# A change to a kernel

A Trainium2 kernel in Tile for eight cores. Each change is traced through the code before it is run; then its result is given, and at the end why.

## The inputs

From the reference program:

~~~python
kernel_name = 'mk_sandwich_d1_jaxref_r8_7b5ef3'
~~~

The reference program's inputs, by name, type and shape, before any split over the cores:

~~~text
L0_attn_x: bfloat16 [4, 512, 128]
L0_attn_Wq: bfloat16 [128, 128]
L0_attn_bq: bfloat16 [128]
L0_attn_Wk: bfloat16 [128, 128]
L0_attn_bk: bfloat16 [128]
L0_attn_Wv: bfloat16 [128, 128]
L0_attn_bv: bfloat16 [128]
L0_attn_Wo: bfloat16 [128, 128]
L0_attn_bo: bfloat16 [128]
L0_attn_rel_bias: bfloat16 [32, 16]
L0_attn_W1: bfloat16 [128, 128]
L0_attn_b1: bfloat16 [128]
L0_attn_W2: bfloat16 [128, 128]
L0_attn_b2: bfloat16 [128]
L0_ffn_ln_scale: bfloat16 [128]
L0_ffn_ln_bias: bfloat16 [128]
L0_ffn_gate_w: bfloat16 [8, 128]
L0_ffn_Wg: bfloat16 [8, 128, 256]
L0_ffn_Wu: bfloat16 [8, 128, 256]
L0_ffn_Wd: bfloat16 [8, 256, 128]
L0_ffn_sWg: bfloat16 [128, 256]
L0_ffn_sWu: bfloat16 [128, 256]
L0_ffn_sWd: bfloat16 [256, 128]
~~~

## The kernel

This version passes the check below.

~~~python
import math
import numpy as np
import ml_dtypes
import concourse.bass as bass
from concourse import mybir
from concourse.masks import make_identity
from concourse.libnrt import PhysicalAddress, get_dma_mask_from_physical, logical_to_physical_core_id
AF = mybir.ActivationFunctionType
OP = mybir.AluOpType
AX = mybir.AxisListType
ET = mybir.EngineType
BF = mybir.dt.bfloat16
FH = mybir.dt.float16
F32 = mybir.dt.float32
I32 = mybir.dt.int32
EPS = 1e-5
ZLIM = 1e30
ORDER = [
    0, 1, 20, 22, 30, 29, 2, 23, -12, 21, 25, 26, -12, 19, 27, -12, 31, 33, 3, -12, 28, -12, 24, 4, -12, 34, -12, 5, 75, -12, 32, 47, -12, 6, -11, 48,
    39, 49, 50, 7, 35, 51, 40, 52, 8, 37, 36, 53, 72, -12, 9, 45, 54, 43, 56, 10, 44, 55, 73, -4, 38, 11, -4, 76, 57, 46, 74, 58, 12, 60, -5, 61, 13,
    77, 64, 63, 41, 14, 79, 78, 59, 15, 126, 80, 42, 129, 16, 65, 127, 67, 135, 68, 132, 130, 86, 62, 176, 125, 69, -4, 133, 97, 66, 17, 138, 70, 177,
    144, 136, 81, 98, 141, 99, 100, 139, 147, 174, 91, 122, 102, 153, 142, 92, 103, 150, 175, 71, 93, 108, 145, 104, 101, 106, 88, 94, 128, 90, 131,
    148, 134, 89, 187, 156, 95, 109, 123, 137, 151, 140, 96, 143, 107, 146, 124, 168, 154, 18, 87, 149, 152, 84, 159, 83, 157, 155, 111, 162, 160,
    105, 165, 82, 158, 178, 163, 110, 171, 85, 114, 180, 117, 161, 166, 191, 113, 179, 169, 194, 164, 199, 192, 195, 167, 172, 115, 202, 193, 183,
    112, 200, 205, 184, 208, 203, 170, 118, 173, 116, 197, 181, 206, 211, 182, 254, 119, 209, 214, 255, 198, 217, 212, 256, 220, 120, 185, 257, 215,
    252, 223, 121, 186, 258, 188, 189, 244, 218, 261, 264, 226, 190, 221, 262, 201, 259, 204, 272, 207, 265, 260, 210, 263, 213, 224, 216, 266, 229,
    269, 267, 247, 227, 271, 268, 196, 232, 230, 248, 219, 222, 277, 225, 233, 235, 270, 279, 284, 273, 236, 238, 275, 280, 241, 276, 249, 239, 250,
    285, 278, 251, 228, 274, 242, 231, 286, 234, 253, 287, 245, 281, 288, 237, 240, 282, 243, 289, 246, 283, -6, 294, -5, 295, 340, 290, 339, 296,
    344, 291, 297, 345, 292, 298, 293, 341, 369, 299, 360, 342, 301, 352, 300, 303, 346, 343, 302, 368, 304, 354, 307, 353, 305, 309, 362, 306, 347,
    361, 315, -1, 370, 348, 308, 310, 317, 311, 349, 335, 355, -10, 312, 318, -10, 350, -9, 323, 313, 316, 336, 319, 314, 371, 337, 320, 356, 321,
    322, 351, 324, 357, 338, 383, 325, 384, 363, 388, 385, 326, 397, 327, 390, 386, 389, 396, 328, 358, 329, 403, 391, 398, 372, 404, 330, 374, 411,
    331, 399, 405, 364, 387, 413, 359, 332, 406, 412, 366, 400, 373, 392, 333, 414, 365, 334, 407, 394, 367, 401, 393, 415, 408, 375, 395, 416, 409,
    402, -4, 376, 410, 417, 377, 378, 418, 379, 380, 419, 381, 420, 422, 421, 423, 382, 424,
]
BANK = [
    0, 2, 1, 3, 4, 0, 5, 0, 5, 0, 5, 4, 1, 2, 4, 3, 1, 0, 2, 4, 1, 3, 2, 5, 1, 0, 4, 2, 5, 3, 4, 2, 4, 5, 1, 0, 5, 1, 2, 0, 5, 3, 1, 0, 5, 3, 1, 0, 4,
    3, 2, 4, 1, 5, 0, 5, 3, 5, 4, 3, 1, 4, 5, 3, 0, 1, 5, 0, 0, 1, 1, 4, 2, 4, 5, 2, 4, 5, 5, 1, 3, 3, 2, 0, 0, 5, 2, 4,
]
EARLY = 27
E8 = ("core_a", "core_b", "hbm")
def input_shard_spec():
    return {"L0_attn_x": (None, E8, None), "L0_attn_rel_bias": (None, E8)}
def _bucket_onehot():
    rel = 511 - np.arange(1024)
    n = -rel
    ret = (n < 0).astype(np.int64) * 16
    n = np.abs(n)
    large = 8 + (np.log(np.maximum(n, 1).astype(np.float32) / np.float32(8)) / np.float32(math.log(128 / 8)) * np.float32(8)).astype(np.int32)
    large = np.minimum(large, 15)
    b = ret + np.where(n < 8, n, large)
    oh = np.zeros((4, 32, 1024), np.float32)
    for jj in range(4):
        oh[jj, b[4 * jj:], np.arange(1024 - 4 * jj)] = 1.0
    return oh.reshape(128, 1024).astype(ml_dtypes.bfloat16)
class _Op:
    __slots__ = ("eng", "fn", "cost", "lat", "grp", "last", "deps", "outs", "prio", "t0", "t1", "idx", "sec")
class _Group:
    def __init__(self, pool):
        self.pool, self.bank, self.left, self.ops = pool, None, 0, []
    @property
    def t(self):
        return self.pool.tiles[self.bank]
class _Banks:
    def __init__(self, tiles):
        self.tiles = tiles
        self.free = [0.0] * len(tiles)
        self.busy = [False] * len(tiles)
        self.turn = 0
class _Plan:
    LAT = {"pe": 197, "dve": 155, "act": 165, "pool": 95, "sp": 1780}
    PAIR = {("act", "dve"): 145, ("dve", "act"): 128, ("dve", "dve"): 127, ("pool", "act"): 74, ("pool", "dve"): 70}
    COLD = 5300
    def __init__(self):
        self.ops, self.writer, self.readers = [], {}, {}
        self.sec, self.delta = "", {}
    def add(self, eng, fn, cost, r=(), w=(), grp=None, lat=None, after=()):
        o = _Op()
        o.eng, o.fn, o.cost, o.grp, o.sec = eng, fn, cost, grp, self.sec
        o.lat = self.LAT[eng] if lat is None else lat
        o.deps, o.outs, o.idx, o.t0, o.t1, o.last = {}, [], len(self.ops), None, None, False
        def dep(p, same_ok=False):
            if p is not None and p is not o:
                lat = self.PAIR.get((p.eng, eng), p.lat)
                if same_ok and p.eng == eng:
                    lat = 0
                o.deps[p] = max(o.deps.get(p, 0), lat)
        r, w = list(r), list(w)
        if grp is not None:
            grp.ops.append(o)
            (w if eng == "pe" else r).append(grp)
        for k in r:
            dep(self.writer.get(k))
        for k in w:
            dep(self.writer.get(k), same_ok=True)
            for p in self.readers.get(k, ()):
                dep(p, same_ok=True)
        for p in after:
            dep(p, same_ok=True)
        for k in w:
            self.writer[k] = o
            self.readers[k] = []
        for k in r:
            self.readers.setdefault(k, []).append(o)
        for p in o.deps:
            p.outs.append(o)
        self.ops.append(o)
        return o
    def fixed(self, order, bank, fill):
        groups = {id(o.grp): o.grp for o in self.ops if o.grp is not None}
        for g, b in zip(groups.values(), bank):
            g.bank = b
        out = []
        for i in order:
            if i >= 0:
                out.append(self.ops[i])
            else:
                f = _Op()
                f.eng, f.fn, f.grp, f.idx = "pe", (lambda i=i: fill(128 * (1 + (-i - 1) % 2), (-i - 1) // 2)), None, i
                out.append(f)
        return out
    @staticmethod
    def again(ops):
        seen = set()
        for o in ops:
            if o.grp is not None and id(o.grp) not in seen:
                seen.add(id(o.grp))
                o.grp.pool.turn = (o.grp.pool.turn + 1) % len(o.grp.pool.tiles)
                o.grp.bank = o.grp.pool.turn
            o.fn()
def kernel(tc, ins, outs):
    nc = tc.nc
    out = outs[0]
    V, S, G, T = nc.vector, nc.scalar, nc.gpsimd, nc.tensor
    I = {k.replace("L0_", ""): v[tuple(slice(None) for _ in v.shape)] for k, v in ins.items()}
    oh_d = nc.inline_tensor(_bucket_onehot(), name="bucket_onehot")
    P = _Plan()
    with (
        tc.sbuf_pool(name="const", bufs=1) as cp,
        tc.psum_pool(name="ps", bufs=1) as pp,
    ):
        def C(shape, dt, name):
            return cp.tile(shape, dt, name=name)
        def C2(shape, dt, name):
            return [C(shape, dt, f"{name}_{h}") for h in range(2)]
        def BC(name, n=128):
            return name[:].to_broadcast([128, n])
        SC = PM = _Banks([pp.tile([128, 512], F32, name=f"sc{i}") for i in range(6)])
        pva = [pp.tile([128, 400], F32, name=f"pva{i}") for i in range(2)]
        PT = [C([128, 512], BF, f"pt{i}") for i in range(8)]
        def mm(o, l, r, start=True, stop=True, loose=False):
            if loose:
                T.matmul(o, lhsT=l, rhs=r, start=start, stop=stop, skip_group_check=True)
            else:
                T.matmul(o, lhsT=l, rhs=r, start=start, stop=stop)
        def pe(fn, cost, **k):
            return P.add("pe", fn, cost, **k)
        def dve(fn, cost, **k):
            return P.add("dve", fn, cost, **k)
        def act(fn, cost, **k):
            return P.add("act", fn, cost, **k)
        def pool(fn, cost, **k):
            return P.add("pool", fn, cost, **k)
        def load(key, o, i, cost=379, eng="sp", lat=1780):
            q = nc.sync if eng == "sp" else nc.scalar
            P.add(eng, lambda: q.dma_start(out=o, in_=i), cost, w=[key], lat=lat, after=loads[-1:] if eng == "sp" else ())
            if eng == "sp":
                loads.append(P.ops[-1])
        loads = []
        xf_d = I["attn_x"].rearrange("b t h -> (b t) h")
        x = C2([128, 128], BF, "x")
        wq, wk, wv = (C([128, 128], BF, n) for n in ("wq", "wk", "wv"))
        w1, w2, wo = (C([128, 128], BF, n) for n in ("w1", "w2", "wo"))
        cols = {n: C([128, 1], BF, n.replace("_", "")) for n in ("attn_bo", "attn_b1", "attn_b2", "ffn_ln_scale", "ffn_ln_bias")}
        rb = C([128, 2], BF, "rb")
        m4 = C([128, 4], F32, "m4")
        rbd = C([128, 2, 4], BF, "rbd")
        oh = C([128, 1024], BF, "oh")
        gw = C([8, 128], BF, "gw")
        wg = C([128, 9, 256], BF, "wg")
        wu = C([128, 9, 256], BF, "wu")
        wd = C([128, 9, 2, 128], BF, "wd")
        def lcol(n, **k):
            load(n, cols[n][:], I[n].unsqueeze(1), **k)
        bqv = C([128, 384], BF, "bqv")
        def lbc(key, o, n):
            load(key, o, bass.AP(I[n].tensor, I[n].offset, [[0, 128], [1, 128]]))
        load("x0", x[0][:], xf_d[0:128, :])
        load("wq", wq[:], I["attn_Wq"][:, :], cost=740, lat=1920, eng="act")
        load("wk", wk[:], I["attn_Wk"][:, :], cost=721)
        lbc("bq", bqv[:, 0:128], "attn_bq")
        lbc("bk", bqv[:, 256:384], "attn_bk")
        load("rb", rb[:], bass.AP(I["attn_rel_bias"].tensor, I["attn_rel_bias"].offset, [[0, 4], [2, 32], [1, 2]]), cost=554)
        load("oh", oh[:], oh_d[:, :], lat=2340)
        load("wv", wv[:], I["attn_Wv"][:, :], lat=2160)
        lbc("bv", bqv[:, 128:256], "attn_bv")
        load("x1", x[1][:], xf_d[128:256, :])
        load("w1", w1[:], I["attn_W1"][:, :])
        load("w2", w2[:], I["attn_W2"][:, :])
        load("wo", wo[:], I["attn_Wo"][:, :])
        for n in ("attn_bo", "attn_b1", "attn_b2", "ffn_ln_scale", "ffn_ln_bias"):
            lcol(n)
        load("gw", gw[:], I["ffn_gate_w"][:, :])
        act(lambda: S.preload_act_table(AF.Exp), 1283, w=["table"])
        ident = C([128, 128], BF, "ident")
        identf = C([128, 128], F32, "identf")
        identh = C([128, 128], FH, "identh")
        sel = C([128, 512], BF, "sel")
        m16 = C([128, 16], F32, "m16")
        mk = C([128, 16, 128], FH, "mk")
        cc = C([128, 256], FH, "cc")
        nhalf = C([128, 2], F32, "nhalf")
        zer = C([128, 400], BF, "zer")
        ones = C([128, 1], FH, "ones")
        va = C2([128, 4, 4, 9], FH, "va")
        cmat = cc[:, 0:128]
        pool(lambda: make_identity(nc, ident[:]), 520, w=["ident"])
        pool(lambda: G.memset(nhalf[:], -0.5), 40, w=["nhalf"])
        dve(lambda: V.memset(zer[:], 0.0), 216, w=["zer"])
        dve(lambda: V.memset(va[0][:], 1.0), 157, w=["va0"])
        idv = ident[:].rearrange("p (jj kt d) -> p kt jj d", jj=4, kt=4)
        selv = sel[:].rearrange("p (kt jj r d) -> p kt jj r d", kt=4, jj=4, r=4)
        def mksel():
            for r in range(4):
                V.tensor_copy(out=selv[:, :, :, r, :], in_=idv)
        dve(mksel, 410, r=["ident"], w=["sel"])
        dve(lambda: V.tensor_copy(out=identh[:], in_=ident[:]), 102, r=["ident"], w=["identh"])
        dve(lambda: V.tensor_reduce(out=m16[:], in_=ident[:].rearrange("p (g d) -> p g d", d=8), axis=AX.X, op=OP.add), 202, r=["ident"], w=["m16"])
        dve(lambda: V.tensor_copy(out=identf[:], in_=ident[:]), 130, r=["ident"], w=["identf"])
        dve(lambda: V.tensor_scalar(out=cmat, in0=ident[:], scalar1=-1.0 / 128, scalar2=None, op0=OP.add), 102, r=["ident"], w=["cmat"])
        dve(lambda: V.memset(va[1][:], 1.0), 157, w=["va1"])
        dve(lambda: V.memset(ones[:], 1.0), 10, w=["ones"])
        dve(lambda: V.tensor_copy(out=mk[:, 0:4, :], in_=m16[:, 0:4].unsqueeze(2).to_broadcast([128, 4, 128])), 335, r=["m16"], w=["mk0"])
        for s in range(1, 4):
            pool(lambda s=s: G.tensor_copy(out=mk[:, 4 * s:4 * s + 4, :], in_=m16[:, 4 * s:4 * s + 4].unsqueeze(2).to_broadcast([128, 4, 128])), 550, r=["m16"], w=[f"mk{s}"])
        def rsq(dst, src, r, w, n=1):
            pool(lambda: G.tensor_tensor(out=dst, in0=src, in1=nhalf[:, 0:n], op=OP.pow), 350 + 155 * n, r=[r, "nhalf"], w=[w])
        wkT = C([128, 512], BF, "wkT")
        wqvT = C([128, 256], BF, "wqvT")
        g = _Group(SC)
        for a in range(2):
            g = _Group(SC)
            sl = slice(a * 256, a * 256 + 256)
            pe(lambda g=g, sl=sl: mm(g.t[:, 0:256], wk[:], sel[:, sl]), 135, r=["wk", "sel"], grp=g)
            act(lambda g=g, sl=sl: S.copy(out=wkT[:, sl], in_=g.t[:, 0:256]), 265, w=[f"wkT{a}"], grp=g)
        wp = pva[1]
        pe(lambda: mm(wp[:, 0:128], wq[:], ident[:]), 70, r=["wq", "ident"], w=["wqp"])
        act(lambda: S.copy(out=wqvT[:, 0:128], in_=wp[:, 0:128]), 160, r=["wqp"], w=["wqT"])
        pe(lambda: mm(wp[:, 128:256], wv[:], ident[:]), 70, r=["wv", "ident"], w=["wvp"])
        act(lambda: S.copy(out=wqvT[:, 128:256], in_=wp[:, 128:256]), 160, r=["wvp"], w=["wvT"])
        bkv = bqv[:, 256:384].rearrange("p (jj kt d) -> p kt jj d", jj=4, kt=4)
        bkr = C([128, 4, 4, 4, 8], BF, "bkr")
        for kt in range(4):
            act(lambda kt=kt: S.copy(out=bkr[:, kt], in_=bkv[:, kt].unsqueeze(2).to_broadcast([128, 4, 4, 8])), 200, r=["bk"], w=[f"bkr{kt}"])
        qz = C2([128, 4, 4, 128], FH, "qz")
        kT = C2([128, 512], FH, "kT")
        vT = C2([128, 128], F32, "vT")
        xc = C2([128, 128], FH, "xc")
        xcf = C2([128, 128], F32, "xcf")
        xcT = C2([128, 128], FH, "xcT")
        xnu = C2([128, 256], FH, "xnu")
        sbx = C2([128, 1], F32, "sbx")
        mv = C2([128, 2], F32, "mv")
        bst = C2([128, 6], F32, "bst")
        ve = C2([128, 1], F32, "ve")
        r0 = C2([128, 1], F32, "r0")
        kk = C2([128, 1], F32, "kk")
        qn = C2([128, 128], FH, "qn")
        qT = C2([128, 128], FH, "qT")
        kn = C2([128, 512], FH, "kn")
        vn = C2([128, 128], FH, "vn")
        def pre(h):
            H = str(h)
            xh = x[h][:]
            dve(lambda: V.bn_stats(out=bst[h][:], in_=xh), 202, r=["x" + H], w=["bst" + H])
            dve(lambda: V.bn_aggr(out=mv[h][:], in_=bst[h][:]), 75, r=["bst" + H], w=["mv" + H])
            vop = dve(lambda: V.tensor_scalar(out=ve[h][:], in0=mv[h][:, 1:2], scalar1=EPS, scalar2=None, op0=OP.add), 62, r=["mv" + H], w=["ve" + H])
            dve(lambda: V.tensor_scalar(out=xc[h][:], in0=xh, scalar1=mv[h][:, 0:1], scalar2=None, op0=OP.subtract), 163, r=["x" + H, "mv" + H], w=["xc" + H], after=[vop])
            rsq(r0[h][:], ve[h][:], "ve" + H, "r0" + H)
            g = _Group(PM)
            pe(lambda: mm(g.t[:, 0:128], xc[h][:], identh[:]), 70, r=["xc" + H, "identh"], grp=g)
            dve(lambda: V.tensor_copy(out=xcT[h][:], in_=g.t[:, 0:128]), 198, w=["xcT" + H], grp=g)
            qv = pva[h]
            pe(lambda: mm(qv[:, 0:128], xcT[h][:], wqvT[:, 0:128]), 70, r=["xcT" + H, "wqT"], w=["pv" + H] + (["wqp", "wvp"] if h else []))
            q0, q1 = slice(0, 128), slice(128, 256)
            dve(lambda: V.scalar_tensor_tensor(out=qn[h][:], in0=qv[:, q0], scalar=r0[h][:], in1=bqv[:, q0], op0=OP.mult, op1=OP.add), 263, r=["pv" + H, "r0" + H, "bq"], w=["qn" + H])
            for a in range(2):
                sl = slice(a * 256, a * 256 + 256)
                g1 = _Group(SC)
                pe(lambda g1=g1, sl=sl: mm(g1.t[:, 0:256], xcT[h][:], wkT[:, sl]), 150, r=["xcT" + H, f"wkT{a}"], grp=g1)
                def kb(g1=g1, sl=sl, a=a):
                    V.scalar_tensor_tensor(out=kn[h][:, sl], in0=g1.t[:, 0:256], scalar=r0[h][:], in1=bkr[:, 2 * a:2 * a + 2].rearrange("p a b c d -> p (a b c d)"), op0=OP.mult, op1=OP.add)
                dve(kb, 396, r=["r0" + H, f"bkr{2 * a}", f"bkr{2 * a + 1}"], w=[f"kn{a}" + H], grp=g1)
            dve(lambda: V.transpose(qT[h][:], qn[h][:]), 202, r=["qn" + H], w=["qT" + H])
            for a in range(2):
                sl = slice(a * 256, a * 256 + 256)
                dve(lambda sl=sl: V.transpose(kT[h][:, sl], kn[h][:, sl]), 335, r=[f"kn{a}" + H], w=[f"kT{a}" + H])
            dve(lambda: V.tensor_tensor(out=qz[h][:, 0, :, :], in0=qT[h][:].unsqueeze(1).to_broadcast([128, 4, 128]), in1=mk[:, 0:4, :], op=OP.mult), 335, r=["qT" + H, "mk0"], w=["qz0" + H])
            for s in range(1, 4):
                pool(lambda s=s: G.tensor_tensor(out=qz[h][:, s, :, :], in0=qT[h][:].unsqueeze(1).to_broadcast([128, 4, 128]), in1=mk[:, 4 * s:4 * s + 4, :], op=OP.mult), 1107, r=["qT" + H, f"mk{s}"], w=[f"qz{s}" + H])
            pe(lambda: mm(qv[:, 128:256], xcT[h][:], wqvT[:, 128:256]), 70, r=["xcT" + H, "wvT"], w=["pv" + H])
            dve(lambda: V.scalar_tensor_tensor(out=vn[h][:], in0=qv[:, q1], scalar=r0[h][:], in1=bqv[:, q1], op0=OP.mult, op1=OP.add), 263, r=["pv" + H, "r0" + H, "bv"], w=["vn" + H])
            g2 = _Group(PM)
            pe(lambda: mm(g2.t[:, 0:128], vn[h][:], identh[:]), 70, r=["vn" + H, "identh"], grp=g2)
            dve(lambda: V.transpose(vT[h][:], g2.t[:, 0:128]), 198, w=["vT" + H], grp=g2)
            pool(lambda: G.tensor_copy(out=va[h][:, :, :, 0:8], in_=vT[h][:].rearrange("p (s k d) -> p s k d", s=4, k=4)), 230, r=["vT" + H], w=["va" + H])
            pool(lambda: G.tensor_scalar(out=xcf[h][:], in0=xh, scalar1=mv[h][:, 0:1], scalar2=None, op0=OP.subtract), 574, r=["x" + H, "mv" + H], w=["xcf" + H])
            pool(lambda: G.tensor_scalar(out=xnu[h][:, 0:128], in0=xcf[h][:], scalar1=r0[h][:], scalar2=None, op0=OP.mult), 574, r=["xcf" + H, "r0" + H], w=["xn" + H])
            pool(lambda: G.tensor_scalar(out=kk[h][:], in0=ve[h][:], scalar1=1.0 / (1.0 + EPS), scalar2=None, op0=OP.add), 175, r=["ve" + H], w=["kk" + H])
        chain = {"exp": None, "n": 0}
        def new_pva(h):
            pe(lambda: mm(pva[h][:, 0:1], zer[:, 0:128], zer[:, 0:1], start=True, stop=False, loose=True), 25, r=["zer"], w=[f"pv{h}", f"acc{h}"])
        def attn(h):
            H = str(h)
            first = [(0, 0), (0, 1), (1, 0), (1, 1), (0, 2), (0, 3), (1, 2), (1, 3)]
            for s, kt in first + [(s, kt) for s in (2, 3) for kt in range(4)]:
                g = _Group(SC)
                pe(lambda g=g, s=s, kt=kt: mm(g.t[:], kT[h][:, kt * 128:kt * 128 + 128], qz[h][:, s, :, :].rearrange("p a b -> p (a b)")), 265, r=[f"kT{kt // 2}" + H, f"qz{s}" + H], grp=g)
                n = chain["n"]
                chain["n"] += 1
                pt = PT[n % 8]
                chain["exp"] = act(lambda g=g, pt=pt: S.activation(pt[:], g.t[:], AF.Exp), 478, w=[f"pt{n % 8}"], grp=g,
                                   after=[chain["exp"]] if chain["exp"] else [])
                def pv(s=s, kt=kt, pt=pt):
                    o = pva[h][:, 0:144].rearrange("p (s q d) -> p s q d", s=4, q=4)
                    for qt in range(4):
                        mm(o[:, s, qt, :], pt[:, qt * 128:qt * 128 + 128], va[h][:, s, kt, :], start=False, stop=(kt == 3), loose=True)
                pe(pv, 105, r=[f"pt{n % 8}", "va" + H], w=[f"pv{h}"])
        strip = C([8, 1024], BF, "strip")
        wt = C([128, 2, 516], BF, "wt")
        wt2 = C2([128, 7, 4, 32], BF, "wt2")
        w1s = C([128, 1], F32, "w1s")
        w1c = C([128, 128], FH, "w1c")
        w2T = C([128, 128], FH, "w2T")
        woB = C([128, 256], FH, "woB")
        w21 = C([128, 128], FH, "w21")
        b21 = C([128, 128], F32, "b21")
        sbb = C([128, 1], F32, "sbb")
        gT = C([128, 8], BF, "gT")
        gwT = C([128, 8], F32, "gwT")
        cgb = C([128, 8], F32, "cgb")
        lnsf = C([128, 1], F32, "lnsf")
        def prep_strip():
            dve(lambda: V.tensor_reduce(out=m4[:], in_=m16[:].rearrange("p (a b) -> p a b", b=4), axis=AX.X, op=OP.add), 75, r=["m16"], w=["m4"])
            dve(lambda: V.tensor_tensor(out=rbd[:], in0=rb[:].unsqueeze(2).to_broadcast([128, 2, 4]), in1=m4[:].unsqueeze(1).to_broadcast([128, 2, 4]), op=OP.mult), 75, r=["rb", "m4"], w=["rbd"])
            for a in range(2):
                g = _Group(PM)
                pe(lambda g=g, a=a: mm(g.t[0:8, :], rbd[:].rearrange("p a b -> p (a b)"), oh[:, a * 512:a * 512 + 512]), 270, r=["rbd", "oh"], grp=g)
                (act if a == 0 else dve)(lambda g=g, a=a, cp_=(S.copy, V.tensor_copy)[a]: cp_(out=strip[:, a * 512:a * 512 + 512], in_=g.t[0:8, :]), (478, 598)[a], w=[f"strip{a}"], grp=g)
            for hh in range(2):
                P.sec = "wt"
                src = strip[4 * hh:4 * hh + 4, :]
                d = P.add("sp", lambda hh=hh, src=src: nc.sync.dma_start(out=wt[:, hh, 0:515], in_=bass.AP(src.tensor, src.offset, [src.ap[0], [16, 32], [1, 515]])), 560, r=["strip0", "strip1"], w=[f"wt{hh}"], lat=1960)
                P.sec = "strip"
                for jj in range(4):
                    e, c, q = dve, 185, V
                    def cpy(hh=hh, jj=jj, q=q):
                        src = wt[:, hh, 508 - 4 * jj:515]
                        q.tensor_copy(out=wt2[hh][:, :, jj, :], in_=bass.AP(src.tensor, src.offset, [src.ap[0], [1, 7], [-16, 32]]))
                    e(cpy, c, r=[f"wt{hh}"], w=[f"wt2{hh}{jj}"])
            last = P.ops[-1]
            big = [
                ("wg0", wg[:, 0:8, :], I["ffn_Wg"].rearrange("e h i -> h e i")),
                ("wu0", wu[:, 0:8, :], I["ffn_Wu"].rearrange("e h i -> h e i")),
                ("wd0", wd[:, 0:8, :, :], I["ffn_Wd"].rearrange("e (i c) h -> i e c h", c=2)),
                ("wg8", wg[:, 8, :], I["ffn_sWg"][:, :]),
                ("wu8", wu[:, 8, :], I["ffn_sWu"][:, :]),
                ("wd8", wd[:, 8, :, :], I["ffn_sWd"].rearrange("(i c) h -> i c h", c=2)),
            ]
            loads.append(d)
            for k, o, i in big:
                load(k, o, i)
        def prep_c():
            dve(lambda: V.tensor_reduce(out=w1s[:], in_=w1[:], axis=AX.X, op=OP.add), 202, r=["w1"], w=["w1s"])
            dve(lambda: V.scalar_tensor_tensor(out=w1c[:], in0=w1s[:].to_broadcast([128, 128]), scalar=-1.0 / 128, in1=w1[:], op0=OP.mult, op1=OP.add), 202, r=["w1s", "w1"], w=["w1c"])
            g = _Group(PM)
            pe(lambda g=g: mm(g.t[:, 0:128], w2[:], cmat), 70, r=["w2", "cmat"], grp=g)
            dve(lambda g=g: V.tensor_copy(out=w2T[:], in_=g.t[:, 0:128]), 198, w=["w2T"], grp=g)
            g = _Group(PM)
            def f(g=g):
                mm(g.t[:, 0:128], w1c[:], w2T[:])
                mm(g.t[:, 128:256], BC(cols["attn_b1"]), w2T[:], stop=False)
                mm(g.t[:, 128:256], BC(cols["attn_b2"]), cmat, start=False)
            pe(f, 190, r=["w1c", "w2T", "attn_b1", "attn_b2", "cmat"], grp=g)
            dve(lambda g=g: V.tensor_tensor(out=cc[:, 128:256], in0=g.t[:, 0:128], in1=cmat, op=OP.add), 202, r=["cmat"], w=["cc"], grp=g)
            dve(lambda g=g: V.tensor_copy(out=w21[:], in_=g.t[:, 0:128]), 198, w=["w21"], grp=g)
            dve(lambda g=g: V.tensor_copy(out=b21[:], in_=g.t[:, 128:256]), 198, w=["b21"], grp=g)
            dve(lambda: V.tensor_tensor_reduce(out=sq[:], in0=b21[:], in1=b21[:], scale=(1.0 + EPS) / 128, scalar=0.0, op0=OP.mult, op1=OP.add, accum_out=sbb[:]), 210, r=["b21"], w=["sbb"])
            g = _Group(PM)
            pe(lambda g=g: mm(g.t[:, 0:256], wo[:], cc[:]), 135, r=["wo", "cc", "cmat"], grp=g)
            dve(lambda g=g: V.tensor_copy(out=woB[:], in_=g.t[:, 0:256]), 331, w=["woB"], grp=g)
            g = _Group(PM)
            pe(lambda g=g: mm(g.t[:, 0:8], gw[:], ident[0:8, 0:8]), 60, r=["gw", "ident"], grp=g)
            dve(lambda g=g: V.tensor_copy(out=gT[:], in_=g.t[:, 0:8]), 70, w=["gT"], grp=g)
            pool(lambda: G.tensor_copy(out=lnsf[:], in_=cols["ffn_ln_scale"][:]), 124, r=["ffn_ln_scale"], w=["lnsf"])
            pool(lambda: G.tensor_scalar(out=gwT[:], in0=gT[:], scalar1=lnsf[:], scalar2=None, op0=OP.mult), 274, r=["gT", "lnsf"], w=["gwT"])
            g = _Group(PM)
            pe(lambda g=g: mm(g.t[:, 0:8], BC(cols["ffn_ln_bias"]), gT[:]), 30, r=["ffn_ln_bias", "gT"], grp=g)
            dve(lambda g=g: V.tensor_copy(out=cgb[:], in_=g.t[:, 0:8]), 73, w=["cgb"], grp=g)
        bs = C2([128, 128], FH, "bs")
        bsT = C2([128, 128], FH, "bsT")
        bias = {}
        sq = C([128, 128], F32, "sq")
        def bias_out(h):
            H = str(h)
            g = _Group(PM)
            def f():
                mm(g.t[:, 0:1], zer[:, 0:128], zer[:, 0:1], start=True, stop=False, loose=True)
                o = g.t[:, 0:128].rearrange("p (b hh qt d) -> p hh qt b d", b=2, hh=2, qt=4)
                vv = va[h][:, :, :, 0:8].rearrange("p (b hh) kt d -> p hh kt b d", b=2)
                for hh in range(2):
                    for dl in range(-3, 4):
                        k0, n = max(0, dl), 4 - abs(dl)
                        st = wt2[hh][:, dl + 3, :, :].rearrange("p a b -> p (a b)")
                        mm(o[:, hh, k0 - dl:k0 - dl + n, :, :], st, vv[:, hh, k0:k0 + n, :, :], start=False, loose=True)
            pe(f, 390, r=["zer", "va" + H] + [f"wt2{a}{b}" for a in range(2) for b in range(4)], grp=g)
            dve(lambda: V.tensor_copy(out=bs[h][:], in_=g.t[:, 0:128]), 198, w=["bs" + H], grp=g)
            dve(lambda: V.transpose(bsT[h][:], bs[h][:]), 202, r=["bs" + H], w=["bsT" + H])
            g2 = _Group(PM)
            pe(lambda: mm(g2.t[:, 0:128], xcT[h][:], w21[:]), 70, r=["xcT" + H, "w21"], grp=g2)
            dve(lambda: V.scalar_tensor_tensor(out=xnu[h][:, 128:256], in0=g2.t[:, 0:128], scalar=r0[h][:], in1=xnu[h][:, 0:128], op0=OP.mult, op1=OP.add), 263, r=["r0" + H, "xn" + H], w=["u1" + H], grp=g2)
            dve(lambda: V.tensor_tensor_reduce(out=sq[:], in0=b21[:], in1=xcf[h][:], scale=2.0 / 128, scalar=0.0, op0=OP.mult, op1=OP.add, accum_out=sbx[h][:]), 210, r=["b21", "xcf" + H], w=["sbx" + H])
            def f2():
                mm(pva[h][:, 144:400], BC(cols["attn_bo"]), cc[:], start=False, stop=False, loose=True)
                mm(pva[h][:, 144:400], identh[:], xnu[h][:], start=False, stop=False, loose=True)
                mm(pva[h][:, 144:400], bsT[h][:], woB[:], start=False, stop=False, loose=True)
            bias[h] = [pe(f2, 400, r=["attn_bo", "cc", "cmat", "identh", "xn" + H, "u1" + H, "bsT" + H, "woB"], w=["acc" + H])]
        t32 = {n: C2([128, 128], F32, n) for n in ("y", "x1c", "x1T", "x1", "fm")}
        t1 = {n: C2([128, 1], F32, n) for n in ("vz", "rec", "sww", "swb", "swx", "t1", "r1", "ssy", "r2", "dxy", "r4", "r4b", "ss4", "ss4b", "nm", "se", "e12", "dn", "rd", "ve5", "nm5", "r5")}
        t2 = {n: C2([128, 2], F32, n) for n in ("mv5",)}
        t8 = {n: C2([128, 8], F32, n) for n in ("lg", "m8", "th", "de", "ex", "em", "w8")}
        bst5 = C2([128, 6], F32, "bst5")
        bsz, bsw = (C([128, 6], F32, n) for n in ("bsz", "bsw"))
        mvz, mvw = (C([128, 2], F32, n) for n in ("mvz", "mvw"))
        sqa = C([128, 128], F32, "sqa")
        x1h = C2([128, 128], FH, "x1h")
        dg = C2([128, 128], FH, "dg")
        rz = C2([128, 16, 1], F32, "rz")
        at = C2([128, 128], FH, "at")
        aT = C2([128, 128], FH, "aT")
        xfT = C2([128, 128], FH, "xfT")
        yo = C2([128, 128], BF, "yo")
        land = [nc.dram_tensor(f"land{h}", [2, 512, 128], BF) for h in range(2)]
        zc = C([128, 2], F32, "zc")
        zj = C([128, 16], F32, "zj")
        def post(h):
            H = str(h)
            A = {k: v[h] for d in (t32, t1, t2, t8) for k, v in d.items()}
            pv = pva[h][:, 0:144].rearrange("p (g d) -> p g d", d=9)
            K = lambda *n: [a + H for a in n]
            dve(lambda: V.reciprocal(out=rz[h][:], in_=pv[:, :, 8:9]), 165, r=K("pv", "acc"), w=K("rz"))
            dve(lambda: V.tensor_tensor(out=at[h][:].rearrange("p (g d) -> p g d", d=8), in0=pv[:, :, 0:8], in1=rz[h][:].to_broadcast([128, 16, 8]), op=OP.mult), 202, r=K("pv", "acc", "rz"), w=K("at"))
            dve(lambda: V.transpose(aT[h][:], at[h][:]), 202, r=K("at"), w=K("aT"))
            pe(lambda: mm(pva[h][:, 144:400], aT[h][:], woB[:], start=False, stop=True, loose=True), 150, r=K("aT") + ["woB"], w=K("acc"))
            z, w = pva[h][:, 144:272], pva[h][:, 272:400]
            def ttr(a, b, scale, o):
                return lambda: V.tensor_tensor_reduce(out=sq[:], in0=a, in1=b, scale=scale, scalar=0.0, op0=OP.mult, op1=OP.add, accum_out=o)
            def axb(o, x, a, b, r, wk):
                return dve(lambda: V.scalar_tensor_tensor(out=A[o][:], in0=x, scalar=a, in1=b, op0=OP.mult, op1=OP.add), 130, r=r, w=[wk])
            if h:
                act(lambda: S.activation(sqa[:], z, AF.Square, scale=(1.0 / 128) ** 0.5, accum_out=A["vz"][:]), 251, r=K("acc"), w=K("vz", "bk"))
            else:
                dve(lambda: V.bn_stats(out=bsz[:], in_=z), 198, r=K("acc"), w=["bsz"])
                dve(lambda: V.bn_aggr(out=mvz[:], in_=bsz[:]), 75, r=["bsz"], w=["mvz"])
            vz, kz = (A["vz"][:], "vz1") if h else (mvz[:, 1:2], "mvz")
            rsq(A["r1"][:], vz, kz, "r1" + H)
            if h:
                act(lambda: S.activation(sqa[:], w, AF.Square, scale=((1.0 + EPS) / 128) ** 0.5, accum_out=A["sww"][:]), 251, r=K("acc"), w=K("sww", "bk"))
            else:
                dve(lambda: V.bn_stats(out=bsw[:], in_=w), 198, r=K("acc"), w=["bsw"])
                dve(lambda: V.bn_aggr(out=mvw[:], in_=bsw[:]), 75, r=["bsw"], w=["mvw"])
                dve(lambda: V.tensor_scalar(out=A["sww"][:], in0=mvw[:, 1:2], scalar1=1.0 + EPS, scalar2=None, op0=OP.mult), 62, r=["mvw"], w=K("sww"))
            dve(ttr(w, b21[:], 2.0 * (1.0 + EPS) / 128, A["swb"][:]), 210, r=K("acc", "bk") + ["b21"], w=K("swb"))
            dve(lambda: V.reciprocal(out=A["rec"][:], in_=vz), 75, r=[kz], w=K("rec"))
            axb("t1", A["sww"][:], A["rec"][:], sbb[:], K("sww", "rec") + ["sbb"], "t1" + H)
            axb("ssy", A["swb"][:], A["r1"][:], A["t1"][:], K("swb", "r1", "t1"), "ssy" + H)
            rsq(A["r2"][:], A["ssy"][:], "ssy" + H, "r2" + H)
            dve(ttr(w, xcf[h][:], 2.0 / 128, A["swx"][:]), 210, r=K("acc", "xcf", "bk"), w=K("swx"))
            axb("dxy", A["swx"][:], A["r1"][:], sbx[h][:], K("swx", "r1", "sbx"), "dxy" + H)
            dve(lambda: V.scalar_tensor_tensor(out=A["y"][:], in0=w, scalar=A["r1"][:], in1=b21[:], op0=OP.mult, op1=OP.add), 263, r=K("acc", "r1", "bk") + ["b21"], w=K("y"))
            dve(lambda: V.tensor_tensor_reduce(out=zj[:], in0=pv[:, :, 8], in1=rz[h][:, :, 0], scale=1.0, scalar=0.0, op0=OP.add, op1=OP.max, accum_out=zc[:, h:h + 1]), 90, r=K("pv", "acc", "rz", "bk"), w=["zc" + H])
            axb("ss4", A["dxy"][:], A["r2"][:], kk[h][:], K("dxy", "r2", "kk"), "ss4" + H)
            rsq(A["r4"][:], A["ss4"][:], "ss4" + H, "r4" + H)
            dve(lambda: V.tensor_scalar(out=A["ss4b"][:], in0=A["ss4"][:], scalar1=1.0 + EPS, scalar2=-EPS, op0=OP.mult, op1=OP.add), 62, r=K("ss4"), w=K("ss4b"))
            rsq(A["r4b"][:], A["ss4b"][:], "ss4b" + H, "r4b" + H)
            dve(lambda: V.scalar_tensor_tensor(out=A["x1c"][:], in0=A["y"][:], scalar=A["r2"][:], in1=xcf[h][:], op0=OP.mult, op1=OP.add), 263, r=K("y", "r2", "xcf"), w=K("x1c"))
            ev1, cv1 = (dve, V.tensor_copy) if h == 0 else (act, S.copy)
            ev1(lambda: cv1(out=x1h[h][:], in_=A["x1c"][:]), 200 if h else 135, r=K("x1c"), w=K("x1h"))
            g = _Group(PM)
            pe(lambda: T.transpose(g.t[:, 0:128], A["x1c"][:], identf[:]), 200, r=K("x1c") + ["identf"], grp=g)
            ev1(lambda: cv1(out=A["x1T"][:], in_=g.t[:, 0:128]), 158 if h else 198, w=K("x1T"), grp=g)
            dve(lambda: V.tensor_scalar(out=dg[h][:], in0=identh[:], scalar1=A["r4"][:], scalar2=None, op0=OP.mult), 163, r=K("r4") + ["identh"], w=K("dg"))
            g1 = _Group(PM)
            pe(lambda: mm(g1.t[:, 0:128], x1h[h][:], dg[h][:]), 70, r=K("x1h", "dg"), grp=g1)
            ev1(lambda: cv1(out=xfT[h][:], in_=g1.t[:, 0:128]), 158 if h else 198, w=K("xfT"), grp=g1)
            pool(lambda: G.tensor_scalar(out=A["x1"][:], in0=A["x1c"][:], scalar1=mv[h][:, 0:1], scalar2=None, op0=OP.add), 574, r=K("x1c", "mv"), w=K("x1"))
            g2 = _Group(PM)
            pe(lambda: mm(g2.t[:, 0:8], A["x1T"][:], gwT[:]), 265, r=K("x1T") + ["gwT"], grp=g2)
            dve(lambda: V.scalar_tensor_tensor(out=A["lg"][:], in0=g2.t[:, 0:8], scalar=A["r4b"][:], in1=cgb[:], op0=OP.mult, op1=OP.add), 138, r=K("r4b") + ["cgb"], w=K("lg"), grp=g2)
            dve(lambda: V.max(out=A["m8"][:], in_=A["lg"][:]), 77, r=K("lg"), w=K("m8"))
            if h == 0:
                pool(lambda: G.tensor_scalar(out=A["nm"][:], in0=A["m8"][:, 0:1], scalar1=-1.0, scalar2=None, op0=OP.mult), 175, r=K("m8"), w=K("nm"))
                chain["exp0"] = act(lambda: S.activation(A["ex"][:], A["lg"][:], AF.Exp, bias=A["nm"][:], accum_out=A["se"][:]), 286, r=K("lg", "nm"), w=K("ex"), lat=50)
            else:
                pool(lambda: G.tensor_scalar(out=A["nm"][:], in0=A["m8"][:, 0:1], scalar1=-0.5, scalar2=None, op0=OP.mult), 175, r=K("m8"), w=K("nm"))
                act(lambda: S.activation(A["th"][:], A["lg"][:], AF.Tanh, bias=A["nm"][:], scale=0.5), 193, r=K("lg", "nm"), w=K("th"), after=[table])
                dve(lambda: V.tensor_scalar(out=A["de"][:], in0=A["th"][:], scalar1=-1.0, scalar2=1.0, op0=OP.mult, op1=OP.add), 73, r=K("th"), w=K("de"))
                dve(lambda: V.reciprocal(out=A["de"][:], in_=A["de"][:]), 119, r=K("de"), w=K("de"))
                dve(lambda: V.scalar_tensor_tensor(out=A["ex"][:], in0=A["th"][:], scalar=1.0, in1=A["de"][:], op0=OP.add, op1=OP.mult, accum_out=A["se"][:]), 77, r=K("th", "de"), w=K("ex"))
            dve(lambda: V.scalar_tensor_tensor(out=A["em"][:], in0=A["lg"][:], scalar=A["m8"][:, 1:2], in1=A["ex"][:], op0=OP.is_ge, op1=OP.mult, accum_out=A["e12"][:]), 138, r=K("lg", "m8", "ex"), w=K("em"))
            dve(lambda: V.scalar_tensor_tensor(out=A["dn"][:], in0=A["se"][:], scalar=EPS, in1=A["e12"][:], op0=OP.mult, op1=OP.add), 70, r=K("em", "ex"), w=K("dn"))
            dve(lambda: V.reciprocal(out=A["rd"][:], in_=A["dn"][:]), 75, r=K("dn"), w=K("rd"))
            pool(lambda: G.tensor_scalar(out=A["w8"][:], in0=A["em"][:], scalar1=A["rd"][:], scalar2=None, op0=OP.mult), 274, r=K("em", "rd"), w=K("w8"))
        sil = [C([128, 512], BF, f"sil{i}") for i in range(3)]
        hsb = [C([128, 2, 256], BF, f"hs{i}") for i in range(5)]
        te = C2([128, 8, 128], BF, "te")
        silu = {"last": None}
        def moe(h):
            H = str(h)
            K = lambda *n: [a + H for a in n]
            A = {k: v[h] for d in (t32, t1, t2, t8) for k, v in d.items()}
            f = pva[h][:, 0:128]
            for pr in (4, 0, 1, 2, 3):
                es = [e for e in (2 * pr, 2 * pr + 1) if e < 9]
                k = len(es)
                hs, sl = hsb[pr], sil[pr % 3]
                gg, gu = _Group(SC), _Group(SC)
                def half(g, wx, es=es):
                    def f():
                        for i, e in enumerate(es):
                            v = wx[:, e, :].rearrange("p (i c) -> p c i", c=2)
                            for c in range(2):
                                o = i * 256 + c * 128
                                mm(g.t[:, o:o + 128], v[:, c, :], xfT[h][:])
                    return f
                pe(half(gg, wg), 140 * k, r=K("xfT") + (["wg8"] if k == 1 else ["wg0"]), grp=gg)
                pe(half(gu, wu), 140 * k, r=K("xfT") + (["wu8"] if k == 1 else ["wu0"]), grp=gu)
                silu["last"] = act(lambda g=gg, sl=sl, k=k: S.activation(sl[:, 0:256 * k], g.t[:, 0:256 * k], AF.Silu), 50 + 214 * k, w=[f"sil{pr % 3}"], grp=gg,
                                   after=[silu["last"]] if silu["last"] else [table])
                dve(lambda g=gu, sl=sl, hs=hs, k=k: V.tensor_tensor(out=hs[:, 0:k, :].rearrange("p a b -> p (a b)"), in0=sl[:, 0:256 * k], in1=g.t[:, 0:256 * k], op=OP.mult), 68 + 267 * k,
                    r=[f"sil{pr % 3}"], w=[f"hs{pr}"], grp=gu)
                if pr < 4:
                    p = _Group(PM)
                    def down(p=p, hs=hs, es=es):
                        for i, e in enumerate(es):
                            for c in range(2):
                                mm(p.t[:, i * 128:i * 128 + 128], hs[:, i, c * 128:c * 128 + 128], wd[:, e, c, :], start=(c == 0), stop=(c == 1))
                    pe(down, 284, r=[f"hs{pr}", "wd0"], grp=p)
                    if h == 1 and pr % 2:
                        dve(lambda p=p, pr=pr: V.tensor_tensor(out=te[h][:, 2 * pr:2 * pr + 2, :], in0=p.t[:, 0:256].rearrange("p (e d) -> p e d", e=2),
                                                               in1=A["w8"][:, 2 * pr:2 * pr + 2].unsqueeze(2).to_broadcast([128, 2, 128]), op=OP.mult), 335, r=K("w8"), w=[f"te{e}" + H for e in es], grp=p)
                    else:
                        for i, e in enumerate(es):
                            act(lambda p=p, i=i, e=e: S.activation(te[h][:, e, :], p.t[:, i * 128:i * 128 + 128], AF.Copy, scale=A["w8"][:, e:e + 1]), 251, r=K("w8"), w=[f"te{e}" + H], grp=p,
                                after=[chain["exp"]])
                    def comb(es=es):
                        for e in es:
                            mm(f, ident[:], te[h][:, e, :], start=False, loose=True)
                    pe(comb, 150, r=["ident"] + [f"te{e}" + H for e in es], w=K("pv", "acc"))
                else:
                    def last(hs=hs):
                        for c in range(2):
                            mm(f, hs[:, 0, c * 128:c * 128 + 128], wd[:, 8, c, :], start=(c == 0), stop=(c == 1), loose=True)
                    pe(last, 145, r=[f"hs{pr}", "wd8"], w=K("pv", "acc"))
            dve(lambda: V.bn_stats(out=bst5[h][:], in_=f), 198, r=K("pv"), w=K("bst5"))
            dve(lambda: V.bn_aggr(out=A["mv5"][:], in_=bst5[h][:]), 75, r=K("bst5"), w=K("mv5"))
            dve(lambda: V.tensor_scalar(out=A["ve5"][:], in0=A["mv5"][:, 1:2], scalar1=EPS, scalar2=None, op0=OP.add), 62, r=K("mv5"), w=K("ve5"))
            rsq(A["r5"][:], A["ve5"][:], "ve5" + H, "r5" + H)
            dve(lambda: V.tensor_scalar(out=A["nm5"][:], in0=A["mv5"][:, 0:1], scalar1=-1.0, scalar2=None, op0=OP.mult), 62, r=K("mv5"), w=K("nm5"))
            act(lambda: S.activation(A["fm"][:], f, AF.Identity, bias=A["nm5"][:]), 251, r=K("pv", "nm5"), w=K("fm"))
            dve(lambda: V.scalar_tensor_tensor(out=yo[h][:], in0=A["fm"][:], scalar=A["r5"][:], in1=A["x1"][:], op0=OP.mult, op1=OP.add), 263, r=K("fm", "r5", "x1"), w=K("yo"))
        bad = C([128, 1], FH, "bad")
        zm = C([128, 2], F32, "zm")
        flag = C([1, 1], I32, "flag")
        def guard():
            pool(lambda: G.tensor_scalar(out=zm[:], in0=zc[:], scalar1=ZLIM, scalar2=None, op0=OP.is_gt), 180, r=["zc0", "zc1"], w=["zm"])
            pool(lambda: G.tensor_tensor(out=bad[:], in0=zm[:, 0:1], in1=zm[:, 1:2], op=OP.add), 150, r=["zm"], w=["bad"])
            g = _Group(PM)
            pe(lambda: mm(g.t[0:1, 0:1], bad[:], ones[:]), 110, r=["bad", "ones"], grp=g)
            dve(lambda: V.tensor_copy(out=flag[:], in_=g.t[0:1, 0:1]), 70, w=["flag"], grp=g)
        nmb = C([128, 16], BF, "nmb")
        nmn = C([128, 16], BF, "nmn")
        def slow(h):
            new = PM.tiles
            for s in range(4):
                for qt in range(4):
                    p = new[qt % 2]
                    mm(p[:], qz[h][:, s, qt, :], kT[h][:])
                    V.tensor_reduce(out=nmb[:, 4 * s + qt:4 * s + qt + 1], in_=p[:], axis=AX.X, op=OP.max)
            V.tensor_scalar(out=nmn[:], in0=nmb[:], scalar1=-1.0, scalar2=None, op0=OP.mult)
            mm(pva[h][:], zer[:, 0:128], zer[:], start=True, stop=False, loose=True)
            pv = pva[h][:, 0:144].rearrange("p (s q d) -> p s q d", s=4, q=4)
            for s in range(4):
                for kt in range(4):
                    sc, pt = new[kt % 2], PT[kt]
                    for qt in range(4):
                        o = sc[:, qt * 128:qt * 128 + 128]
                        mm(o, kT[h][:, kt * 128:kt * 128 + 128], qz[h][:, s, qt, :], stop=False)
                        mm(o, nmn[:, 4 * s + qt:4 * s + qt + 1].to_broadcast([128, 128]), ident[:], start=False)
                    S.activation(pt[:], sc[:], AF.Exp)
                    for qt in range(4):
                        mm(pv[:, s, qt, :], pt[:, qt * 128:qt * 128 + 128], va[h][:, s, kt, :], start=False, stop=(kt == 3), loose=True)
        def sec(name, fn, *a):
            P.sec, n = name, len(P.ops)
            fn(*a)
            return P.ops[n:]
        sec("pre0", pre, 0)
        sec("strip", prep_strip)
        sec("pre1", pre, 1)
        sec("pva0", new_pva, 0)
        sec("attn0", attn, 0)
        sec("prep", prep_c)
        sec("bias0", bias_out, 0)
        sec("pva1", new_pva, 1)
        sec("attn1", attn, 1)
        sec("bias1", bias_out, 1)
        marks = [sec("post0", post, 0)]
        table = act(lambda: S.preload_act_table(AF.Silu), 1283, after=[chain["exp"], chain["exp0"]])
        marks.append(sec("post1", post, 1))
        sec("guard", guard)
        for h in range(2):
            marks[h] = marks[h] + sec(f"moe{h}", moe, h)
        order = P.fixed(ORDER, BANK, lambda n, b: mm(SC.tiles[b][:, 0:n], zer[:, 0:128], zer[:, 0:n]))
        with tc.manual_schedule(engines={ET.PE, ET.Activation, ET.DVE, ET.Pool, ET.SP}):
            for o in order[:EARLY]:
                o.fn()
            with tc.collective(replica_groups=[list(range(8))], shared_outs=[land[0][:, :, :], land[1][:, :, :]], sems=2) as col8:
                for o in order[EARLY:]:
                    o.fn()
                redo = nc.values_load(flag[0:1, 0:1], engines=(ET.PE, ET.Activation, ET.DVE, ET.Pool), min_val=0, max_val=256)
                with tc.If(redo > 0, preferred_fallthrough_block=False):
                    for h in range(2):
                        slow(h)
                        P.again(bias[h])
                        P.again(marks[h])
                for arm in tc.SwitchCoreId([ET.Pool, ET.SP, ET.Activation]):
                    base = arm.logical - arm.logical % 8
                    rank = arm.logical % 8
                    phys = [logical_to_physical_core_id(base + r, arm.node_id_4, trn_type="TRN2") for r in range(8)]
                    pa = PhysicalAddress.from_phys(phys[0], node_id=arm.node_id_4)
                    if not rank:
                        col8.wait_entry_barrier(synchronizes=[])
                    for h in range(2):
                        if rank:
                            pieces = [([bass.Src(yo[h][64 * bl:64 * bl + 64, :])],
                                       [bass.Dst(land[h][bl, 64 * rank:64 * rank + 64, :], rid=pa.rid, pnc=pa.pnc, write_sem=col8.sems[h].sem)]) for bl in range(2)]
                            col8.remote_dma_fused([bass.RemoteDMATransfer(dma_engine_mask=get_dma_mask_from_physical(arm.pa.phys, phys[0]), pieces=pieces)])
                        else:
                            (nc.sync, nc.scalar)[h].dma_start(out=out[2 * h:2 * h + 2, 0:64, :], in_=yo[h][:])
                            n = sum(bin(get_dma_mask_from_physical(phys[r], phys[0])).count("1") for r in range(1, 8))
                            col8.wait_inc(col8.sems[h], n, acquire=[land[h][:, :, :]])
                            (nc.sync, nc.scalar)[h].dma_start(out=out[2 * h:2 * h + 2, 64:512, :].rearrange("b (p t) f -> b p (t f)", p=16),
                                                              in_=land[h][:, 64:512, :].rearrange("b (p t) f -> b p (t f)", p=16))
~~~

## The check

Each version is built for the chip and then run in the instruction-level simulator with its race detector on. The run must end, and the outputs must be finite and agree with the reference within bounds. A version can fail by a data race, a semaphore race, a deadlock, NaN or inf, wrong values, a read of memory that it has not written, or a refusal by the build. The simulator fills memory that was never written with NaN and refuses most reads of bytes that still belong to an earlier tile. Tile gives a tile its slot at its first write; tiles of one tag take their slots in the order in which the code first writes them, while other ready work may be reordered; a deadlock over slots is found when the kernel is built.

## Change 1, to the kernel above

~~~diff
--- before.py
+++ after.py
@@ -318,7 +318,7 @@
                 n = chain["n"]
                 chain["n"] += 1
                 pt = PT[n % 8]
-                chain["exp"] = act(lambda g=g, pt=pt: S.activation(pt[:], g.t[:], AF.Exp), 478, w=[f"pt{n % 8}"], grp=g,
+                chain["exp"] = act(lambda g=g, pt=pt: S.activation(pt[:], g.t[:], AF.Exp, scale=60.0), 478, w=[f"pt{n % 8}"], grp=g,
                                    after=[chain["exp"]] if chain["exp"] else [])
                 def pv(s=s, kt=kt, pt=pt):
                     o = pva[h][:, 0:144].rearrange("p (s q d) -> p s q d", s=4, q=4)
~~~

### Trace

1. The diff has one hunk. In `attn`, the activation that fills `pt` from `g.t` gains `scale=60.0`. It touches the eight `PT` tiles (`[128, 512]` bf16), read from the six `sc` banks, for both halves. No semaphore, tag, shape or index changes, and the declared cost 478, `w=` and `grp=` stay.

2. Is the operand legal? An immediate float scale on ScalarE reading PSUM and writing bf16 SBUF is used elsewhere: `AF.Tanh ... scale=0.5`. The Trainium skill (ScalarE: Activation LUTs) gives `func(scale * in + bias)` with an immediate or pointer scale. Legal.

3. Does order change? `ORDER` and `BANK` are constants, and the op count is unchanged. For h=0, n runs 0..15: n=0 writes `PT[0]`, n=7 `PT[7]`, n=8 `PT[0]` again, n=15 `PT[7]`. For h=1, n runs 16..31 over the same tiles. The reads in `pv` name the same tiles. No access, wait or bank moves, so races and slots are as before.

4. What values reach `pva`? Each `pt` holds exp(60·l) in place of exp(l). `pv` multiplies by `va[h][:, s, kt, :]`, whose ninth column is 1.0, so `pva[h]` column 8 of each group holds the sum of exp(60·l) over 512 keys. `at` is then a softmax at sixty times the logits: a finite but wrong attention if nothing follows.

5. Does something follow? `post` computes `zc[:, h]` as the max over 16 groups of `pv[:, :, 8] + rz`, sum plus reciprocal. `guard` compares with `ZLIM` = 1e30 and sums the two columns into `bad`; a matmul with `ones` counts partitions into `flag`, at most 256, matching `max_val=256`. `redo > 0` enters `slow(h)`.

6. Is the redo free of the new scale? `slow` has its own line, `S.activation(pt[:], sc[:], AF.Exp)`, unchanged. It builds row maxima in `nmb`, then issues `mm(pva[h][:], zer[:, 0:128], zer[:], start=True, ...)` over all 400 columns, clearing the wrong sums, and adds `nmn` through `ident`. `qz`, `kT` and `va` were finished earlier and are not damaged by the scale. `P.again(bias[h])` adds the bias columns back, and `P.again(marks[h])` reruns post and moe. `chain["exp"]` and `attn` are not in `marks`, so 60 does not enter again.

7. Does the redo reach the output? `yo[h]` is rewritten in moe before the `SwitchCoreId` arms send it. The `If` stands before those arms, so the sends read the redone `yo`. Inside `again`, groups take banks by `turn`, six in rotation, and Tile tracks the dependences. The softmax table is used again after Silu; the Trainium skill says a compiler pass puts a load before every activation that needs one.

8. Does the guard fire on every core? Each core decides for its own shard. The sum must pass 1e30, which is about 60·l > 69, so l near 1.15 for one entry anywhere among 256 rows and 16 heads; or a reciprocal above 1e30. If no row does, the wrong softmax stays. The input scales are not printed.

9. Does overflow arise? fp32 and bf16 top out near exp(88.7), so l above about 1.48 gives inf in `pt`, then `rz` = 0 and `at` = inf·0 = NaN in the fast pass. The compare still sees inf in column 8, a sum of non-negative terms, so the redo would run and overwrite `pva` and everything after it; but the check counts inf on the way. Whether any logit passes 1.48 is not in the printed lines.

10. Weighing. Structure is untouched, so B, C, D, G and H have no ground. The riskiest point is the value of `pt`: logits too small leave F, logits too large risk E. Between them the guard fires and `slow` yields the unscaled softmax. The factor 60 fits a deliberate push of moderate logits past 1e30 to exercise that arm. The closing lines are `redo > 0` and the reset of `pva` in `slow`. The forecast leans narrowly to a pass through the redo, with overflow and wrong values as the remaining risks.

Verdict before the run: it passes the check (chance of passing: 50 in 100).

### Result

The version produced NaN or inf.

~~~text
concourse.bass_interp.WorkerFailure: Worker process crashed during simulation: 1 (exit code 1), 2 (exit code 1), 3 (exit code 1), 4 (exit code 1), 5 (exit code 1), 6 (exit code 1), 7 (exit code 1), 8 (exit code 1)
Worker 1 raised bass_rust.NonfiniteError: dt.float32@sc1_101_set:[[512, 128], [1, 512]]_acted has 19927 nonfinite elements, 30.40618896484375%
(The other workers' errors are in this exception's `raised`, and on stderr.)
~~~

## Why change 1 failed

Another version passed the same check. Against the failing version:

~~~diff
--- before.py
+++ after.py
@@ -15,6 +15,7 @@
 I32 = mybir.dt.int32
 EPS = 1e-5
 ZLIM = 1e30
+SHIFT = -20.0
 ORDER = [
     0, 1, 20, 22, 30, 29, 2, 23, -12, 21, 25, 26, -12, 19, 27, -12, 31, 33, 3, -12, 28, -12, 24, 4, -12, 34, -12, 5, 75, -12, 32, 47, -12, 6, -11, 48,
     39, 49, 50, 7, 35, 51, 40, 52, 8, 37, 36, 53, 72, -12, 9, 45, 54, 43, 56, 10, 44, 55, 73, -4, 38, 11, -4, 76, 57, 46, 74, 58, 12, 60, -5, 61, 13,
@@ -209,12 +210,13 @@
         mk = C([128, 16, 128], FH, "mk")
         cc = C([128, 256], FH, "cc")
         nhalf = C([128, 2], F32, "nhalf")
+        shift = C([128, 1], F32, "shift")
         zer = C([128, 400], BF, "zer")
         ones = C([128, 1], FH, "ones")
         va = C2([128, 4, 4, 9], FH, "va")
         cmat = cc[:, 0:128]
         pool(lambda: make_identity(nc, ident[:]), 520, w=["ident"])
-        pool(lambda: G.memset(nhalf[:], -0.5), 40, w=["nhalf"])
+        pool(lambda: (G.memset(nhalf[:], -0.5), G.memset(shift[:], SHIFT)), 80, w=["nhalf", "shift"])
         dve(lambda: V.memset(zer[:], 0.0), 216, w=["zer"])
         dve(lambda: V.memset(va[0][:], 1.0), 157, w=["va0"])
         idv = ident[:].rearrange("p (jj kt d) -> p kt jj d", jj=4, kt=4)
@@ -318,7 +320,7 @@
                 n = chain["n"]
                 chain["n"] += 1
                 pt = PT[n % 8]
-                chain["exp"] = act(lambda g=g, pt=pt: S.activation(pt[:], g.t[:], AF.Exp, scale=60.0), 478, w=[f"pt{n % 8}"], grp=g,
+                chain["exp"] = act(lambda g=g, pt=pt: S.activation(pt[:], g.t[:], AF.Exp, bias=shift[:]), 478, w=[f"pt{n % 8}"], grp=g,
                                    after=[chain["exp"]] if chain["exp"] else [])
                 def pv(s=s, kt=kt, pt=pt):
                     o = pva[h][:, 0:144].rearrange("p (s q d) -> p s q d", s=4, q=4)
~~~

The changed line `S.activation(pt[:], g.t[:], AF.Exp, scale=60.0)` computes exp(60·l). In fp32 the exponential overflows above about 88.7, so every score above about 1.48 becomes inf. The message reports an activation result over a 128 by 512 view of `sc1`: 19927 of 65536 is 30.4%, so about three scores in ten passed that limit. The site is a score tile in `attn`: the message does not print the instruction, but the other activations over such a view, the `AF.Silu` in `moe` and the `AF.Exp` in `slow`, come later, and the kernel at the top, which differs only by the scale, passes. The deciding rule, that a nonfinite value on the way fails, comes from the check and the message. `tc.If(redo > 0, ...)` cannot help, because the value is flagged before `guard` runs.

The passing kernel was protected by the absent scale: its limit is l near 88.7. The repair's third hunk removes the scale, which cures the fault. Its `bias=shift[:]` of -20 cancels in the softmax, since numerator and denominator share it, and moves the limit to about 108.7.

On a chip only the checker objects, as far as the code shows (not run): column 8 of `pva` becomes inf, which exceeds `ZLIM`, and `slow` resets `pva` and rebuilds the unscaled softmax before `yo` is sent.

The trace in hindsight. Step 10 went wrong. Step 9 had the mechanism and the 1.48 limit, then left it open because the logits are not printed; step 10 read the factor 60 as "a deliberate push of moderate logits" and leaned to a pass. The two ends of the window stood in steps 8 and 9 but were not set against each other. The guard needs a sum above 1e30, at l near 1.15 (about 1.05 if all 512 keys were that large), and overflow starts at 1.48. Leaving aside the reciprocal that step 8 names, which needs a row of scores all below about -1.15, a pass therefore needed the largest score on each of the eight cores to fall in a band about 0.4 wide. The scores come from normalised rows, with eight products per head and no 1/sqrt(8) visible, so values beyond 1.5 were to be expected.

Step 2's example does not fit its claim: the `AF.Tanh` line reads and writes fp32 tiles in SBUF; the `AF.Square` lines are the ones with an immediate scale that read PSUM, and they write fp32. Step 4 calls the attention finite, which step 9 rightly qualifies. Step 5 says `flag` counts partitions; it counts partition and half pairs, up to 256. Step 8's "256 rows and 16 heads" is wrong too: the 16 groups of `pva` are s=4 by q=4, four head slices by four query tiles, so the two halves hold 4096 score rows per core. The wrong-values risk of step 8 goes with the scale, and the passing version does not have it.

To carry over. When a factor is put inside an exponential that a later range guard is meant to rescue, compute the input at which the guard fires and the input at which fp32 overflows. Under a check that rejects inf on the way, and leaving aside a guard that also fires on small sums through a reciprocal, only the band between them can pass through the redo.
